# A change to a kernel

A Trainium2 kernel in raw Bass. Each change is traced through the code before it is run; then its result is given, and at the end why.

## The inputs

The reference program's inputs, by name, type and shape:

~~~text
x: float32 [128, 32, 256]
cond_2048: float32 [128, 256]
L0_cond_W_ih: float32 [256, 768]
L0_cond_W_hh: float32 [256, 768]
L0_cond_b_ih: float32 [768]
L0_cond_b_hh: float32 [768]
L0_ffn_w_gate_up: float32 [2048, 256]
L0_ffn_w_proj: float32 [256, 1024]
~~~

## The kernel

This version passes the check below. Parts that the changes do not touch are left out, as marked.

~~~python
from contextlib import ExitStack
import concourse.bass as bass
from concourse import mybir
ALU = mybir.AluOpType
ACT = mybir.ActivationFunctionType
F32 = mybir.dt.float32
F32R = mybir.dt.float32r
BF16 = mybir.dt.bfloat16
P = 128
KD = 2
GS = 4
QG = 64
EPS = 2.0 ** -23
RING = 4
LEAD = 8
SR = 12
XR = 24
PE_BEFORE = [["C6", "G0", "in", "C7", "U0", "G1", "S", "n"], ["G2", "U2", "in", "D0"],
             ["G4", "U4", "in", "D2"], ["G6", "U6", "in", "G7", "D4", "U7"]]
PE_AFTER = [["U1"], ["n", "G3", "U3", "D1"], ["n", "G5", "U5", "D3"], ["n", "D5"]]
PE_ONSET = [["G0", "in", "U0"], ["n", "G1", "U1"]]
PE_FIRST = [["G6", "U6", "in", "G7", "U7"], ["n", "D4", "D5"]]
PE_LAST = [["G6", "U6", "G7", "D4", "U7"], ["D5"]]
# ... lines 24 to 30 stand in the diff
    B, T, D = x.shape
    H = w_proj_t.shape[0]
    HT = H // P
    NG = T // GS
    G3 = 3 * D
    assert B == P and D == KD * P and HT == 8 and w_gate_up_t.shape[1] == 2 * H and GS == 4
    with ExitStack() as ctx:
        def sb(name, shape, dt=F32):
# ... lines 39 to 41 left out
        def sem(name):
            return ctx.enter_context(nc.semaphore(name))
# ... lines 44 to 46 left out
        ps_out = psum("ps_out", [P, GS, D])
        ps_t = psum("ps_t", [P, 512])
        ps_hT = ps_t[:, 0:D].rearrange("p (k b) -> p k b", k=KD)
        ps_sq = ps_t[:, D:D + GS]
        x_ring = sb("x_ring", [P, XR, D])
        xT_all = sb("xT_all", [P, KD, T, P])
        cT = sb("cT", [P, KD, P])
        xT_hi = sb("xT_hi", [P, 2, KD, P], F32R)
        xT_lo = sb("xT_lo", [P, 2, KD, P], F32R)
        wi_hi = sb("wi_hi", [P, KD, G3], F32R)
        wi_lo = sb("wi_lo", [P, KD, G3], F32R)
        wh_hi = sb("wh_hi", [P, KD, G3], F32R)
        wh_lo = sb("wh_lo", [P, KD, G3], F32R)
# ... lines 60 to 63 left out
        ones = sb("ones", [P, 1])
# ... lines 65 to 73 left out
        st_hi = sb("st_hi", [P, KD, SR, P], F32R)
        st_lo = sb("st_lo", [P, KD, SR, P], F32R)
        wguT = sb("wguT", [P, KD, 2 * H], F32R)
        wpT = sb("wpT", [P, HT, D], F32R)
# ... lines 78 to 83 left out
        sg, gsg, hid, hid_sq = (work[:, 2 * i:2 * i + 2, :] for i in range(4))
        hid_hi = sb("hid_hi", [P, RING, 512], F32R)
        hid_lo = sb("hid_lo", [P, RING, 512], F32R)
        sq_sum = sb("sq_sum", [P, 512])
        ms = sb("ms", [P, GS])
        inv = sb("inv", [P, GS])
        minus_half = sb("minus_half", [P, GS])
        o_st = sb("o_st", [P, GS, D])
        wi, wh = (work[:, 4 * i:4 * i + 3, :].rearrange("p j c -> p (j c)")
                  .rearrange("p (k n) -> p k n", k=KD) for i in range(2))
        raw = x_ring[:].rearrange("p t d -> p (t d)")
        wgu = raw[:, 0:KD * 2 * H].rearrange("p (k n) -> p k n", k=KD)
        wpj = raw[:, KD * 2 * H:KD * 2 * H + HT * D].rearrange("p (j d) -> p j d", j=HT)
# ... lines 97 to 100 left out
        b_hi = hid_lo[0:2, 0:2, :].rearrange("p j c -> p (j c)")
        N_IN, RZ, N_HID = slice(0, D), slice(D, 3 * D), slice(3 * D, 4 * D)
        GATES = (slice(0, D), slice(2 * D, G3), slice(D, 2 * D))
        bias_part = work[:, 3, :]
        ld_x0, ld_x1, ld_x2, ld_x4, ld_xr, ld_x, ld_c, ld_cT, ld_b = (
            sem(n) for n in ("ld_x0", "ld_x1", "ld_x2", "ld_x4", "ld_xr", "ld_x", "ld_c", "ld_cT", "ld_b"))
        ld_wi, ld_wh = ([sem(f"{n}_{gate}") for gate in "rnz"] for n in ("ld_wi", "ld_wh"))
        ld_bias_n, ld_bias_rz = sem("ld_bias_n"), sem("ld_bias_rz")
        ld_w = [sem(f"ld_w{i}") for i in range(6)]
        zeroed, consts, warm_ok = sem("zeroed"), sem("consts"), sem("warm_ok")
        wi_hi_ok, wi_ok, wh_hi_ok, wh_ok = sem("wi_hi_ok"), sem("wi_ok"), sem("wh_hi_ok"), sem("wh_ok")
        b_zero_ok, b_sum_ok, b_hi_ok, b_split_ok = (sem(n) for n in ("b_zero_ok", "b_sum_ok", "b_hi_ok", "b_split_ok"))
        bias_ok = sem("bias_ok")
        q_sum = sem("q_sum")
        q_abs_ok, q_sign_ok, q_mean_ok = sem("q_abs_ok"), sem("q_sign_ok"), sem("q_mean_ok")
        q_scale_ok, q_diff_ok, q_keep_ok = sem("q_scale_ok"), sem("q_diff_ok"), sem("q_keep_ok")
        q_mag_ok, q_kept_ok, q_signed_ok, q_w_ok = (
            sem(n) for n in ("q_mag_ok", "q_kept_ok", "q_signed_ok", "q_w_ok"))
        r_sum, rz_sum, n_sum, hT = sem("r_sum"), sem("rz_sum"), sem("n_sum"), sem("hT")
        r_ok, rz_ok, n_ok, h_hi, x_hi = (sem(n) for n in ("r_ok", "rz_ok", "n_ok", "h_hi", "x_hi"))
# ... lines 121 to 127 stand in the diff
        sg_ok, hid_hi_ok, hid_sq_ok = sem("sg_ok"), sem("hid_hi_ok"), sem("hid_sq_ok")
        gsg_ok, hid_ok, hid_lo_ok = sem("gsg_ok"), sem("hid_ok"), sem("hid_lo_ok")
        sq_added, sq_last, lo_last = sem("sq_added"), sem("sq_last"), sem("lo_last")
        limb_1, limb_2, limb_3, rest_1 = (sem(n) for n in ("limb_1", "limb_2", "limb_3", "rest_1"))
        down, sq_tok, ms_ok, inv_ok, o_last, o_ok, stored = (
            sem(n) for n in ("down", "sq_tok", "ms_ok", "inv_ok", "o_last", "o_ok", "stored"))
        rows_read = sem("rows_read")
        def early(t):
# ... lines 136 to 141 left out
        halves = (slice(0, P), slice(P, 2 * P))
        hT_early = (ps_t[:, 0:P], ps_ffn[:, 1, 0:P])
        def in_limbs(G):
            return G <= NG - 2
        limbs = [q[:, 0, :] for q in (q_mean, q_kept, q_scale)]
        def product(G, j, kind):
            return 2 * HT * G + 2 * j + ("gate", "up").index(kind)
        FIRST_ALONE = 2 * HT * (NG - 2)
        def product_bank(p):
            if p < FIRST_ALONE:
                return ps_ffn[:, p % 3, :]
            turn = (p - FIRST_ALONE) % 4
            return ps_rz[:] if turn == 0 else ps_ffn[:, (FIRST_ALONE + turn - 1) % 3, :]
        def gate_bank(G, j):
            return product_bank(product(G, j, "gate"))
        def up_bank(G, j):
            return product_bank(product(G, j, "up"))
        def last_tile(half):
# ... lines 160 to 165 stand in the diff
            first = GS * G % SR
            return parts[:, k, first:first + GS, :].rearrange("p s b -> p (s b)")
        units = [("gu", 0), ("gu", HT), ("pj", 0), ("gu", 4), ("gu", HT + 4), ("pj", 4)]
        NU = len(units)
        def unit_part(u, gate_up, proj):
            kind, r = units[u]
            if kind == "gu":
                return gate_up[:, :, r * P:(r + 4) * P]
            return proj[:, r:r + 4, :].rearrange("p j d -> p (j d)").rearrange("p (a c) -> p a c", a=2)
        q_sums = ps_out[:].rearrange("p s d -> p (s d)").rearrange("p (a c) -> p a c", a=2)
        block = ctx.enter_context(nc.Block())
        @block.sync
        def _(sp):
# ... lines 179 to 181 left out
            def load_unit(u):
                kind, r = units[u]
                cols = slice(r * P, (r + 4) * P)
                to, src = (wgu[:, :, cols], gu[:, :, cols]) if kind == "gu" else (wpj[:, r:r + 4], pj[:, r:r + 4])
                sp.dma_start(to, src).then_inc(ld_w[u], 16)
            def load_gate(i):
                for to, w, landed in ((wi, w_ih, ld_wi), (wh, w_hh, ld_wh)):
                    sp.dma_start(to[:, :, GATES[i]],
                                 w.rearrange("(k p) n -> p k n", p=P)[:, :, GATES[i]]).then_inc(landed[i], 16)
            def load_inputs(first, last, landed):
                sp.dma_start(xT_all[:, :, first:last, :], xt[:, :, first:last, :]).then_inc(landed, 16)
# ... lines 193 to 212 left out
            for G in range(NG - 1):
                sp.wait_ge(o_ok, G + 1)
                sp.dma_start(out[:, bass.ts(G, GS), :], o_st[:]).then_inc(stored, 16)
                if G == (T - XR) // GS - 1:
                    sp.dma_start(x_ring[:, 0:T - XR, :], x[:, XR:T, :]).then_inc(ld_x, 16)
            for first, last in ((0, 2), (2, 3)):
                sp.wait_ge(o_last, last)
                sp.dma_start(out[:, T - GS + first:T - GS + last, :], o_st[:, first:last, :]).then_inc(stored, 16)
            sp.wait_ge(stored, 16 * (NG + 2))
        @block.gpsimd
        def _(pool):
            nc.gpsimd.memset(q_ones[:], 0.0).then_inc(zeroed, 1)
            nc.gpsimd.memset(ident[:], 0.0).then_inc(zeroed, 1)
            nc.gpsimd.memset(ones[:], 1.0).then_inc(consts, 1)
            nc.gpsimd.memset(minus_half[:], -0.5).then_inc(consts, 1)
# ... lines 228 to 233 left out
                nc.gpsimd.memset(block_ones, 1.0).then_inc(consts, 1)
            pool.wait_ge(consts, 5)
            nc.gpsimd.memset(ones_b[:], 1.0).then_inc(consts, 1)
            def input_lo(t):
                pool.wait_ge(x_hi, t + 1)
                if t > 1:
                    pool.wait_ge(r_ok, min(t, LEAD))
# ... lines 241 to 251 stand in the diff
                pool.wait_ge(q_signed_ok, u)
                nc.gpsimd.tensor_tensor(q_kept[:], q_keep[:], q_mag, ALU.mult).then_inc(q_kept_ok, 1)
            def signed(u):
                pool.wait_ge(q_kept_ok, u + 1)
                pool.wait_ge(q_sign_ok, u + 1)
                if u:
                    pool.wait_ge(q_w_ok, u)
                nc.gpsimd.tensor_tensor(q_signed[:], q_kept[:], q_sign[:, u % 2], ALU.mult).then_inc(q_signed_ok, 1)
            for t in range(1, LEAD + 2):
# ... lines 261 to 267 left out
                if LEAD - 3 < t < LEAD:
                    pool.wait_ge(ld_bias_rz, 32)
                    cols = slice(0, D) if t == LEAD - 2 else slice(D, 2 * D)
                    nc.gpsimd.tensor_tensor(bias[:, 0, cols], bias[:, 0, cols], bias_part[:, cols],
                                            ALU.add).then_inc(bias_ok, 1)
            def low_part(G, j):
                pool.wait_ge(hid_hi_ok, 8 * G + j + 1)
                nc.gpsimd.tensor_tensor(hid_lo[:, j % RING], hid[:, j % 2], f32(hid_hi[:, j % RING]),
                                        ALU.subtract).then_inc(hid_lo_ok, 1)
            def add_square(G, j):
                pool.wait_ge(hid_sq_ok, 8 * G + j + 1)
                if j > 1:
                    pool.wait_ge(sq_added, 7 * G + j - 1)
                nc.gpsimd.tensor_tensor(sq_sum[:], sq_sum[:], hid_sq[:, j % 2],
                                        ALU.add).then_inc(sq_added, 1)
            def tile(G, j):
                n = 8 * G + j
                if j == HT - 1 and in_limbs(G):
# ... lines 286 to 293 stand in the diff
                if j:
                    add_square(G, j)
            def finish(G):
                pool.wait_ge(ms_ok, G + 1)
                nc.gpsimd.tensor_tensor(inv[:], ms[:], minus_half[:], ALU.pow).then_inc(inv_ok, 1)
            for G in range(NG):
                alone = G >= NG - 2
                if G:
                    tile(G - 1, 7)
                    if not alone:
                        finish(G - 1)
                for j in range(HT - 1):
                    if alone and j == 0:
                        pool.wait_ge(limb_3, G)
# ... lines 308 to 314 stand in the diff
                act.wait_ge(r_sum, t + 1)
                nc.scalar.activation(rz[:, 0:D], rz_bank(t)[:, 0:D], ACT.Sigmoid).then_inc(r_ok, 1)
            def z_gate(t):
                act.wait_ge(rz_sum, t + 1)
                nc.scalar.activation(z_early, rz_bank(t)[:, D:2 * D], ACT.Sigmoid).then_inc(rz_ok, 1)
            def rz_gates(t):
                act.wait_ge(rz_sum, t + 1)
# ... lines 322 to 333 left out
            def state_hi(t):
                act.wait_ge(hT, t + 1)
                nc.scalar.copy(state(st_hi, t), ps_hT).then_inc(h_hi, 1)
            def state_hi_early(t):
                for k, (read, done) in enumerate(((hT_left, h_hi_left), (hT, h_hi))):
                    act.wait_ge(read, t + 1)
                    nc.scalar.copy(state(st_hi, t)[:, k], hT_early[k]).then_inc(done, 1)
# ... lines 341 to 345 left out
            def hidden_hi(G, j):
                act.wait_ge(hid_ok, 8 * G + j + 1)
                nc.scalar.copy(hid_hi[:, j % RING], hid[:, j % 2]).then_inc(hid_hi_ok, 1)
            def hidden_square(G, j):
                if j == 0:
                    if G >= NG - 2:
                        act.wait_ge(limb_3, G)
                    elif G:
                        act.wait_ge(sq_tok, G)
                    nc.scalar.activation(sq_sum[:], hid[:, 0], ACT.Square).then_inc(hid_sq_ok, 1)
                    return
                if j >= 3:
                    act.wait_ge(sq_added, 7 * G + j - 2)
                elif G:
                    act.wait_ge(sq_added, 7 * G)
                nc.scalar.activation(hid_sq[:, j % 2], hid[:, j % 2], ACT.Square).then_inc(hid_sq_ok, 1)
# ... lines 362 to 364 left out
            def last_silu(half):
                cols, gate_to, _, n = last_tile(half)
                act.wait_ge(gate, n)
                nc.scalar.activation(sg[:, 1, cols], gate_to, ACT.Sigmoid).then_inc(sg_ok, 1)
            def last_hi(half):
                cols, _, _, n = last_tile(half)
                act.wait_ge(hid_ok, n)
                nc.scalar.copy(hid_hi[:, RING - 1, cols], hid[:, 1, cols]).then_inc(hid_hi_ok, 1)
            def last_square(half):
                cols, _, _, n = last_tile(half)
                act.wait_ge(hid_ok, n)
                act.wait_ge(sq_added, 7 * NG - 2)
                nc.scalar.activation(hid_sq[:, 1, cols], hid[:, 1, cols], ACT.Square).then_inc(sq_last, 1)
            def first_limb(G):
                act.wait_ge(sq_added, 7 * (G + 1))
                if G:
                    act.wait_ge(sq_tok, G)
                else:
                    act.wait_ge(q_scale_ok, NU)
                nc.scalar.copy(limbs[0], sq_sum[:]).then_inc(limb_1, 1)
            def second_limb(G):
# ... lines 386 to 388 left out
                nc.scalar.copy(limbs[1], sq_sum[:]).then_inc(limb_2, 1)
# ... lines 390 to 398 left out
            def first_signs(half):
                signs = nc.scalar.activation(q_sign[:, 0, half], unit_part(0, wgu, wpj)[:, half], ACT.Sign)
                if half == 1:
                    signs.then_inc(q_sign_ok, 1)
            def q_weights(u):
                act.wait_ge(q_signed_ok, u + 1)
                nc.scalar.copy(unit_part(u, wguT, wpT), q_signed[:]).then_inc(q_w_ok, 1)
# ... lines 406 to 410 left out
            def w_ih_hi(i):
                act.wait_ge(ld_wi[i], 16)
                nc.scalar.copy(wi_hi[:, :, GATES[i]], wi[:, :, GATES[i]]).then_inc(wi_hi_ok, 1)
            def w_hh_hi(i):
                act.wait_ge(ld_wh[i], 16)
                nc.scalar.copy(wh_hi[:, :, GATES[i]], wh[:, :, GATES[i]]).then_inc(wh_hi_ok, 1)
            xt = x_t.rearrange("(k p) t b -> p k t b", p=P)
            act.dma_start(xT_all[:, :, 0:1, :], xt[:, :, 0:1, :]).then_inc(ld_x0, 16)
            act.dma_start(cT[:], cond_t.rearrange("(k p) b -> p k b", p=P)).then_inc(ld_cT, 16)
            act.wait_ge(consts, 1)
# ... lines 421 to 432 stand in the diff
                u, odd = divmod(t, 2)
                if t:
                    r_gate(t)
                if odd:
                    q_abs_of(u + 1)
                elif u >= 2:
                    q_weights(u - 2)
# ... lines 440 to 448 left out
                elif odd:
                    q_signs(u)
                elif t:
# ... lines 452 to 462 left out
                elif t < LEAD - 1:
# ... lines 464 to 467 left out
            for t in range(LEAD, T):
                g, s = divmod(t, GS)
                G = g - LEAD // GS
# ... lines 471 to 497 left out
                squares = G and s == 0
                if squares:
# ... lines 500 to 505 left out
                if squares:
# ... lines 507 to 509 left out
                if s < 3 and not squares:
# ... lines 511 to 529 left out
            G = NG - 1
# ... lines 531 to 541 left out
            act.wait_ge(o_last, GS)
            act.dma_start(out[:, T - 1, :], o_st[:, GS - 1, :]).then_inc(stored, 16)
        @block.vector
        def _(dve):
            def reset(t):
                dve.wait_ge(r_ok if early(t) else rz_ok, t + 1)
                dve.wait_ge(n_sum, t + 1)
                nc.vector.tensor_tensor(r_hn[:], rz[:, 0:D], n_bank(t)[:, D:2 * D], ALU.mult).then_inc(r_hn_ok, 1)
            def candidate(t):
                dve.wait_ge(r_hn_ok, t + 1)
                nc.vector.tensor_tensor(n_pre[:], r_hn[:], n_bank(t)[:, 0:D], ALU.add).then_inc(n_pre_ok, 1)
            def kept_state(t):
                if early(t):
                    dve.wait_ge(rz_ok, t + 1)
                nc.vector.tensor_tensor(zh[:], z_early if early(t) else rz[:, D:2 * D], h_nat[:, (t + 1) % 2, :],
                                        ALU.mult).then_inc(zh_ok, 1)
            def new_state(t):
                dve.wait_ge(n_ok, t + 1)
                dve.wait_ge(zh_ok, t + 1)
                nc.vector.scalar_tensor_tensor(out=zm_n[:], in0=rz[:, D:2 * D], scalar=1.0, in1=n_act[:],
                                               op0=ALU.subtract, op1=ALU.mult).then_inc(zm_n_ok, 1)
                dve.wait_ge(zm_n_ok, t + 1)
                nc.vector.tensor_tensor(h_nat[:, t % 2, :], zh[:], zm_n[:], ALU.subtract).then_inc(h_ok, 1)
            def new_state_early(t):
                dve.wait_ge(n_ok, t + 1)
                dve.wait_ge(zh_ok, t + 1)
                nc.vector.scalar_tensor_tensor(out=zm_n_early, in0=z_early, scalar=1.0, in1=n_act[:],
                                               op0=ALU.subtract, op1=ALU.mult).then_inc(zm_n_ok, 1)
                dve.wait_ge(zm_n_ok, t + 1)
                for c, done in zip(halves, (h_left, h_ok)):
                    nc.vector.tensor_tensor(h_nat[:, t % 2, c], zh[:, c], zm_n_early[:, c],
                                            ALU.subtract).then_inc(done, 1)
            def first_new_state():
                dve.wait_ge(n_ok, 1)
                dve.wait_ge(ld_c, 16)
                nc.vector.tensor_tensor(zh[:], h_nat[:, 1, :], n_act[:], ALU.subtract).then_inc(zh_ok, 1)
                dve.wait_ge(rz_ok, 1)
                dve.wait_ge(zh_ok, 1)
                nc.vector.tensor_tensor(zm_n_early, z_early, zh[:], ALU.mult).then_inc(zm_n_ok, 1)
                dve.wait_ge(zm_n_ok, 1)
                for c, done in zip(halves, (h_left, h_ok)):
                    nc.vector.tensor_tensor(h_nat[:, 0, c], zm_n_early[:, c], n_act[:, c], ALU.add).then_inc(done, 1)
            def state_lo_early(t):
                for k, (read, done) in enumerate(((h_hi_left, h_lo_left), (h_hi, h_lo))):
                    dve.wait_ge(read, t + 1 + k)
                    nc.vector.tensor_tensor(state(st_lo, t)[:, k], hT_early[k], f32(state(st_hi, t)[:, k]),
                                            ALU.subtract).then_inc(done, 1)
            def state_lo(t):
                dve.wait_ge(h_hi, t + 2)
                nc.vector.tensor_tensor(state(st_lo, t), ps_hT, f32(state(st_hi, t)),
                                        ALU.subtract).then_inc(h_lo, 1)
            def input_lo(t):
                dve.wait_ge(x_hi, t + 1)
                nc.vector.tensor_tensor(xT_lo[:, t % 2], xT_all[:, :, t, :], f32(xT_hi[:, t % 2]),
                                        ALU.subtract).then_inc(x_lo, 1)
            def gated(G, j):
                dve.wait_ge(sg_ok, 8 * G + j + 1)
                nc.vector.tensor_tensor(gsg[:, j % 2], sg[:, j % 2], gate_bank(G, j),
                                        ALU.mult).then_inc(gsg_ok, 1)
            def hidden(G, j):
                n = 8 * G + j
                dve.wait_ge(gsg_ok, n + 1)
                dve.wait_ge(up, n + 1)
                if n >= 2:
                    dve.wait_ge(hid_sq_ok, n - 1)
                    dve.wait_ge(hid_lo_ok, n - 1)
                nc.vector.tensor_tensor(hid[:, j % 2], gsg[:, j % 2], up_bank(G, j),
                                        ALU.mult).then_inc(hid_ok, 1)
            def mean_square(G):
# ... lines 611 to 616 stand in the diff
                dve.wait_ge(ld_x, 16 if GS * G < XR else 32)
# ... lines 618 to 625 stand in the diff
                    if G == NG - 1:
                        last.then_inc(o_last, 1)
                    elif G >= NG - 3 and s == 1:
                        last.then_inc(rows_read, 1)
                if G < NG - 1:
                    last.then_inc(o_ok, 1)
            def last_gated(half):
                cols, gate_from, _, n = last_tile(half)
                dve.wait_ge(sg_ok, n)
                nc.vector.tensor_tensor(gsg[:, 1, cols], sg[:, 1, cols], gate_from, ALU.mult).then_inc(gsg_ok, 1)
            def last_hidden(half):
                cols, _, up_from, n = last_tile(half)
                dve.wait_ge(gsg_ok, n)
                dve.wait_ge(up, n)
                dve.wait_ge(hid_sq_ok, HT * NG - 2)
                dve.wait_ge(hid_lo_ok, HT * NG - 2)
                nc.vector.tensor_tensor(hid[:, 1, cols], gsg[:, 1, cols], up_from, ALU.mult).then_inc(hid_ok, 1)
            def last_lo(half):
                cols, _, _, n = last_tile(half)
                dve.wait_ge(hid_hi_ok, n)
                nc.vector.tensor_tensor(hid_lo[:, RING - 1, cols], hid[:, 1, cols], f32(hid_hi[:, RING - 1, cols]),
                                        ALU.subtract).then_inc(lo_last, 1)
            def first_rest(G):
                dve.wait_ge(limb_1, G + 1)
                nc.vector.tensor_tensor(sq_sum[:], sq_sum[:], limbs[0], ALU.subtract).then_inc(rest_1, 1)
            def third_limb(G):
                dve.wait_ge(limb_2, G + 1)
                dve.wait_ge(rest_1, G + 1)
                nc.vector.tensor_tensor(limbs[2], sq_sum[:], limbs[1], ALU.subtract).then_inc(limb_3, 1)
# ... lines 655 to 657 left out
            def difference(u):
                dve.wait_ge(q_scale_ok, u + 1)
                nc.vector.tensor_tensor(q_diff, q_scale[:], q_abs[:, u % 2], ALU.subtract).then_inc(q_diff_ok, 1)
            def kept(u, halves=(0, 1)):
# ... lines 662 to 664 left out
                p = slice(halves[0], halves[-1] + 1)
# ... lines 666 to 668 left out
            def magnitude(u):
# ... lines 670 to 672 left out
                nc.vector.tensor_tensor(q_mag, q_abs[:, u % 2], q_diff, ALU.add).then_inc(q_mag_ok, 1)
            def quantised(u):
# ... lines 675 to 677 left out
                nc.vector.tensor_tensor(q_kept[:], q_keep[:], q_mag, ALU.mult).then_inc(q_kept_ok, 1)
            def signed(u):
# ... lines 680 to 683 left out
                nc.vector.tensor_tensor(q_signed[:], q_kept[:], q_sign[:, u % 2], ALU.mult).then_inc(q_signed_ok, 1)
# ... lines 685 to 688 left out
            nc.vector.tensor_scalar(neg_ones[:], ident[:], 0.0, -1.0, ALU.mult, ALU.add)
            dve.wait_ge(ld_b, 32)
            nc.vector.tensor_tensor(b_all[:, RZ], b_all[:, RZ], b_rows[:, 0:2 * D], ALU.add).then_inc(b_sum_ok, 1)
# ... lines 692 to 695 left out
            nc.vector.scalar_tensor_tensor(out=b_split[0:2, :], in0=f32(b_hi), scalar=ident[0:2, 1:2], in1=b_all,
                                           op0=ALU.mult, op1=ALU.subtract).then_inc(b_split_ok, 1)
            def w_ih_lo(i):
                dve.wait_ge(wi_hi_ok, i + 1)
                cols = GATES[i]
                nc.vector.tensor_tensor(wi_lo[:, :, cols], wi[:, :, cols], f32(wi_hi[:, :, cols]),
                                        ALU.subtract).then_inc(wi_ok, 1)
            def w_hh_lo(i):
                dve.wait_ge(wh_hi_ok, i + 1)
# ... lines 705 to 714 stand in the diff
            state_lo_early(0)
            for t in range(1, LEAD):
                u, odd = divmod(t, 2)
                reset(t)
                candidate(t)
                kept_state(t)
                new_state_early(t)
                if t == 1:
                    scales(0)
                elif t == 2:
                    magnitude(0)
                elif t == 3:
                    difference(1)
                elif not odd:
                    scales(u)
                elif t < LEAD - 1:
# ... lines 731 to 737 left out
                elif t == 2:
                    quantised(0)
                    scales(1)
                elif t == 3:
                    kept(1)
                    magnitude(1)
                elif not odd:
                    difference(u)
                    kept(u, (0,) if t < LEAD - 2 else (0, 1))
                elif t < LEAD - 1:
# ... lines 748 to 751 left out
            for t in range(LEAD, T):
                g, s = divmod(t, GS)
                G = g - LEAD // GS
                last = g == NG - 1
                squares = G and s == 0
# ... lines 757 to 768 left out
                if squares:
# ... lines 770 to 786 left out
                if squares:
                    third_limb(G - 1)
                    hidden(G, 0)
                    mean_square(G - 1)
# ... lines 791 to 794 left out
                if s == 0 and not squares:
# ... lines 796 to 808 left out
                if squares:
# ... lines 810 to 812 left out
            for G in (NG - 2, NG - 1):
# ... lines 814 to 816 left out
                gated(G, 1)
                third_limb(G - 1)
                hidden(G, 1)
                mean_square(G - 1)
                gated(G, 2)
                rows_out(G - 1)
                hidden(G, 2)
# ... lines 824 to 836 stand in the diff
            def hi_passes(dst, hi, w_hi, w_lo, cols):
                for k in range(KD):
                    pe.matmul(dst, hi[:, k, :], w_hi[:, k, cols], start=False, stop=False, skip_group_check=True)
                    pe.matmul(dst, hi[:, k, :], w_lo[:, k, cols], start=False, stop=False, skip_group_check=True)
            def lo_pass(dst, lo, w_hi, cols, stop):
                for k in range(KD):
                    mm = pe.matmul(dst, lo[:, k, :], w_hi[:, k, cols], start=False, stop=stop and k == KD - 1,
                                   skip_group_check=True)
                return mm
            def bias_rows(dst, cols, start):
                return pe.matmul(dst, neg_ones[:], b_split[:, cols], start=start, stop=False, skip_group_check=True)
# ... lines 848 to 852 left out
            def input_rz(t):
# ... lines 854 to 859 left out
                dst, cols = rz_bank(t), slice(0, 2 * D)
                hi_passes(dst, xT_hi[:, t % 2], wi_hi, wi_lo, cols)
                lo_pass(dst, xT_lo[:, t % 2], wi_hi, cols, False)
            def input_n_part(t, part):
                if t > 3 and part == 0:
                    pe.wait_ge(n_seed, t - 3)
                dst, cols, hi, lo = n_bank(t)[:, 0:D], slice(2 * D, G3), xT_hi[:, t % 2], xT_lo[:, t % 2]
                for x_part, w, k in (((hi, wi_hi, part), (hi, wi_lo, part)) if part < 2
                                     else ((lo, wi_hi, 0), (lo, wi_hi, 1))):
                    pe.matmul(dst, x_part[:, k, :], w[:, k, cols], start=False, stop=False, skip_group_check=True)
            def input_n(t):
                if t > 3:
                    pe.wait_ge(n_seed, t - 3)
                dst, cols = n_bank(t)[:, 0:D], slice(2 * D, G3)
                hi_passes(dst, xT_hi[:, t % 2], wi_hi, wi_lo, cols)
                lo_pass(dst, xT_lo[:, t % 2], wi_hi, cols, False)
            def state_product(t):
                hi, lo = state(st_hi, t - 1), state(st_lo, t - 1)
                cols = slice(0, D if early(t) else 2 * D)
                dst = rz_bank(t)[:, cols]
                if early(t - 1):
                    for k, ok in ((0, h_hi_left), (1, h_hi)):
                        pe.wait_ge(ok, t + k)
                        for w in (wh_hi, wh_lo):
                            pe.matmul(dst, hi[:, k, :], w[:, k, cols], start=False, stop=False, skip_group_check=True)
                    for k, ok in ((0, h_lo_left), (1, h_lo)):
                        pe.wait_ge(ok, t)
                        mm = pe.matmul(dst, lo[:, k, :], wh_hi[:, k, cols], start=False, stop=k == KD - 1,
                                       skip_group_check=True)
                    mm.then_inc(r_sum if early(t) else rz_sum, 1)
                else:
                    pe.wait_ge(h_hi, t + 1)
                    hi_passes(dst, hi, wh_hi, wh_lo, cols)
                    pe.wait_ge(h_lo, t)
                    lo_pass(dst, lo, wh_hi, cols, True).then_inc(rz_sum, 1)
                hid = n_bank(t)[:, D:2 * D]
                hi_passes(hid, hi, wh_hi, wh_lo, slice(2 * D, G3))
                lo_pass(hid, lo, wh_hi, slice(2 * D, G3), True).then_inc(n_sum, 1)
                if early(t):
                    cols = slice(D, 2 * D)
                    pe.wait_ge(r_ok, t + 1)
                    hi_passes(rz_bank(t)[:, cols], hi, wh_hi, wh_lo, cols)
                    lo_pass(rz_bank(t)[:, cols], lo, wh_hi, cols, True).then_inc(rz_sum, 1)
            def transpose_state(t):
                pe.wait_ge(h_ok, t + 1)
                if t % GS == 0 and t > LEAD:
                    pe.wait_ge(ms_ok, (t - LEAD) // GS)
                for k in range(KD):
                    mm = pe.transpose(ps_hT[:, k, :], h_nat[:, t % 2, k * P:(k + 1) * P], ident[:])
                mm.then_inc(hT, 1)
            def hidden_product(bank, G, row_tile, signal):
                for k in range(KD):
                    w = wguT[:, k, row_tile * P:(row_tile + 1) * P]
                    for i, part in enumerate((st_hi, st_lo)):
                        mm = pe.matmul(bank, w, group_state(part, G, k),
                                       start=(k == 0 and i == 0), stop=(k == KD - 1 and i == 1))
                mm.then_inc(signal, 1)
            def bank_free(p):
                q = p - (3 if p < FIRST_ALONE else 4)
                if q >= 0 and p != FIRST_ALONE:
                    pe.wait_ge(hid_ok if q % 2 else gsg_ok, q // 2 + 1)
            def gate_product(G, j):
                if G == 0 and j in (0, 4):
                    pe.wait_ge(q_w_ok, 1 if j == 0 else 4)
                if j == 0:
                    pe.wait_ge(h_hi, GS * (G + 1) + 1)
                    pe.wait_ge(h_lo, GS * (G + 1))
                bank_free(product(G, j, "gate"))
                hidden_product(gate_bank(G, j), G, j, gate)
            def up_product(G, j):
# ... lines 930 to 932 left out
                hidden_product(up_bank(G, j), G, HT + j, up)
            def down_product(G, j):
# ... lines 935 to 937 left out
                elif j == 0 and G >= NG - 2:
                    first_down(G)
                    return
                elif j == 0:
                    pe.wait_ge(o_ok, G)
                for part, ok in ((hid_hi, hid_hi_ok), (hid_lo, hid_lo_ok)):
                    pe.wait_ge(ok, 8 * G + j + 1)
                    for s in range(GS):
                        mm = pe.matmul(ps_out[:, s, :], part[:, j % RING, s * P:(s + 1) * P], wpT[:, j, :],
                                       start=(j == 0 and s % 2 == 0 and part is hid_hi),
                                       stop=(j == HT - 1 and part is hid_lo), skip_group_check=True)
                if j == HT - 1:
                    mm.then_inc(down, 1)
            def first_down(G):
                pe.wait_ge(hid_hi_ok, 8 * G + 1)
                pe.wait_ge(hid_lo_ok, 8 * G + 1)
                for steps in ((0, 1), (2, 3)):
                    if steps[0]:
                        pe.wait_ge(o_ok, G)
                    else:
                        pe.wait_ge(rows_read, G - (NG - 3))
                    for part in (hid_hi, hid_lo):
                        for s in steps:
                            pe.matmul(ps_out[:, s, :], part[:, 0, s * P:(s + 1) * P], wpT[:, 0, :],
                                      start=s % 2 == 0 and part is hid_hi, stop=False, skip_group_check=True)
            def token_squares(G):
# ... lines 964 to 970 left out
                else:
                    pe.wait_ge(sq_added, 7 * (G + 1))
                    parts, one = [sq_sum[:]], ones[:]
                if G:
                    pe.wait_ge(ms_ok, G)
                for s in range(GS):
                    for i, part in enumerate(parts):
                        mm = pe.matmul(ps_sq[:, s:s + 1], part[:, s * P:(s + 1) * P], one,
                                       start=i == 0, stop=i == len(parts) - 1)
                mm.then_inc(sq_tok, 1)
            def last_product(half, kind):
                cols, gate_to, up_to, _ = last_tile(half)
                if half == "a":
                    bank_free(product(NG - 1, HT - 1, kind))
                elif kind == "up":
                    pe.wait_ge(gsg_ok, HT * NG - 1)
                row_tile = HT - 1 if kind == "gate" else 2 * HT - 1
                for k in range(KD):
                    w = wguT[:, k, row_tile * P:(row_tile + 1) * P]
                    for i, part in enumerate((st_hi, st_lo)):
# ... lines 991 to 1026 stand in the diff
                if u:
                    pe.wait_ge(q_mean_ok, u)
                for a in halves:
                    mm = pe.matmul(q_sums[:, a], q_ones[:], q_abs[:, u % 2, a, :], start=True, stop=True)
                if 1 in halves:
                    mm.then_inc(q_sum, 1)
            def ffn_item(G, item):
# ... lines 1034 to 1041 stand in the diff
                    gate_product(G, int(which))
                elif kind == "U":
                    up_product(G, int(which))
                elif kind == "D":
                    down_product(G, int(which))
                elif kind == "C":
                    down_product(G - 1, int(which))
                else:
                    token_squares(G - 1)
            def busy(count):
                for _ in range(count):
                    pe.matmul(ps_ffn[:, 2, :], q_keep[:, 0, 0:P], q_keep[:, 0, :], start=True, stop=True)
            def first_input(i, dst):
                cols = GATES[i]
                pe.wait_ge(wi_hi_ok, i + 1)
                for part in (xT_hi, xT_lo):
                    if part is xT_lo and i == 0:
                        pe.wait_ge(x_lo_early, 1)
# ... lines 1060 to 1069 stand in the diff
            def first_state(i, dst, summed):
                hi, lo = state(st_hi, -1), state(st_lo, -1)
                cols = GATES[i]
                pe.wait_ge(wh_hi_ok, i + 1)
                for part in (hi, lo):
                    if part is lo and i == 0:
                        pe.wait_ge(c_lo, 1)
# ... lines 1077 to 1083 stand in the diff
                mm.then_inc(summed, 1)
            pe.wait_ge(warm_ok, 1)
            busy(12)
            pe.wait_ge(consts, 5)
            pe.wait_ge(b_split_ok, 1)
            seed_rz(0)
            first_input(0, ps_rz[:, 0:D])
            first_state(0, ps_rz[:, 0:D], r_sum)
# ... lines 1092 to 1097 left out
            for t in range(LEAD):
# ... lines 1099 to 1102 left out
                elif t == 2:
                    q_group_sums(1)
                elif t and t % 2 == 0:
# ... lines 1106 to 1117 left out
            for t in range(LEAD, T):
                g, s = divmod(t, GS)
                G = g - LEAD // GS
# ... lines 1121 to 1125 left out
                if s == 3 and g == NG - 1:
# ... lines 1127 to 1132 left out
                for item in before:
                    if item == "in":
                        input_rz(t + 1)
                    elif item == "n":
                        input_n(t + 1)
                    elif G or item[0] not in "CS":
# ... lines 1139 to 1147 left out
            for item in PE_ALONE:
                ffn_item(NG - 2, item)
            for item in PE_END:
                ffn_item(NG - 1, item)
# ... lines 1152 to 1155 left out
def kernel(**inputs):
# ... lines 1157 to 1162 left out
    for i, (name, axes) in enumerate(_INS):
        a = _np.ascontiguousarray(_np.transpose(inputs[name], axes))
        arrays[f"in_{i}_{name}_dram"] = a
        args.append(nc.dram_tensor(f"in_{i}_{name}_dram", a.shape, _mybir.dt.from_np(a.dtype), kind="ExternalInput").ap())
# ... lines 1167 to 1173 left out
~~~

## The check

Each version is built for the chip and then run in the instruction-level simulator with its race detector on. The run must end, and the outputs must be finite and agree with the reference within bounds. A version can fail by a data race, a semaphore race, a deadlock, NaN or inf, wrong values, a read of memory that it has not written, or a refusal by the build. The simulator fills memory that was never written with NaN and refuses most reads of bytes that still belong to an earlier tile. The race detector takes semaphore waits and drains, with what follows from them, as order. Queue order serves between TensorE's matmuls and transposes, except in the row-tile case below; on another engine it does not order a compute instruction's write after an earlier compute instruction's read, whatever the distance. It also counts as data races, when nothing orders them, two engines on one PSUM bank and 32-partition quadrant, reads included; two matmuls from different row tiles of one tiling mode into one bank and quadrant; and two Pool instructions in which different Q7 cores both read or both write the same 16 partitions, the cores being counted from each operand's start partition. A wait on an engine's compute instruction covers its earlier compute instructions. Most reads of SBUF or PSUM bytes last written under another tensor's name are refused, padding included.

## Change 1, to the kernel above

~~~diff
--- before.py
+++ after.py
@@ -24,7 +24,7 @@
 PE_ALONE = ["G0", "C6", "U0", "G1", "U1", "C7", "G2", "U2", "S", "G3", "U3", "G4", "D0", "D1", "U4", "D2", "G5",
             "U5", "D3", "G6", "U6", "D4", "G7", "U7", "D5"]
 PE_END = ["G0", "C6", "U0", "G1", "U1", "C7", "G2", "U2", "S", "G3", "U3", "G4", "D0", "D1", "U4", "D2", "G5",
-          "U5", "D3", "G6", "U6", "D4", "Ga", "Ua", "Gb", "Ub", "D5", "Ta", "T6", "Tb", "E0", "E2"]
+          "U5", "D3", "G6", "U6", "D4", "Ga", "Ua", "Gb", "Ub", "D5", "H6", "T0", "T2", "Ta", "Tb", "L0", "L1", "L2", "L3"]
 def f32(ap):
     return ap.bitcast(F32)
 def gru_ffn(nc, x, x_t, cond, cond_t, w_ih, w_hh, b_ih, b_hh, w_gate_up_t, w_proj_t, out):
@@ -121,7 +121,7 @@
         x_lo_early, c_lo = sem("x_lo_early"), sem("c_lo")
         rz_seed, n_seed = sem("rz_seed"), sem("n_seed")
         h_left, hT_left, h_hi_left, h_lo_left = (sem(n) for n in ("h_left", "hT_left", "h_hi_left", "h_lo_left"))
-        wi_z_ok = sem("wi_z_ok")
+        wh_z_ok = sem("wh_z_ok")
         r_hn_ok, n_pre_ok, zh_ok, zm_n_ok, h_ok, h_lo, x_lo = (
             sem(n) for n in ("r_hn_ok", "n_pre_ok", "zh_ok", "zm_n_ok", "h_ok", "h_lo", "x_lo"))
         gate, up = sem("gate"), sem("up")
@@ -160,6 +160,7 @@
             cols = slice(0, 2 * P) if half == "a" else slice(2 * P, 4 * P)
             banks = (gate_bank(NG - 1, HT - 1), up_bank(NG - 1, HT - 1)) if half == "a" else (ps_n[:], ps_rz[:])
             return cols, banks[0][:, cols], banks[1][:, cols], HT * NG + (half == "b")
+        last_sq = (ps_sq[:, 0:2], up_bank(NG - 1, HT - 2)[:, 0:2])
         def state(parts, t):
             return parts[:, :, t % SR, :]
         def group_state(parts, G, k):
@@ -241,11 +242,9 @@
                 nc.gpsimd.tensor_tensor(xT_lo[:, t % 2], xT_all[:, :, t, :], f32(xT_hi[:, t % 2]),
                                         ALU.subtract).then_inc(x_lo_early, 1)
             input_lo(0)
-            pool.wait_ge(h_hi, 1)
-            nc.gpsimd.tensor_tensor(state(st_lo, -1), cT[:], f32(state(st_hi, -1)), ALU.subtract).then_inc(c_lo, 1)
-            pool.wait_ge(wi_hi_ok, 3)
-            nc.gpsimd.tensor_tensor(wi_lo[:, :, GATES[2]], wi[:, :, GATES[2]], f32(wi_hi[:, :, GATES[2]]),
-                                    ALU.subtract).then_inc(wi_z_ok, 1)
+            pool.wait_ge(wh_hi_ok, 3)
+            nc.gpsimd.tensor_tensor(wh_lo[:, :, GATES[2]], wh[:, :, GATES[2]], f32(wh_hi[:, :, GATES[2]]),
+                                    ALU.subtract).then_inc(wh_z_ok, 1)
             def quantised(u):
                 pool.wait_ge(q_mag_ok, u + 1)
                 pool.wait_ge(q_keep_ok, u + 1)
@@ -286,8 +285,12 @@
                     add_square(G, j)
                     low_part(G, j)
                     return
+                if n == NG * HT - 3:
+                    add_square(G, j)
+                    return
                 if n == NG * HT - 2:
                     add_square(G, j)
+                    pool.wait_ge(hid_lo_ok, n)
                     low_part(G, j)
                     return
                 low_part(G, j)
@@ -308,7 +311,10 @@
                     tile(G, j)
                     if alone and j == 0:
                         finish(G - 1)
-            finish(NG - 1)
+            for half in range(2):
+                pool.wait_ge(ms_ok, NG + half)
+                cols = slice(2 * half, 2 * half + 2)
+                nc.gpsimd.tensor_tensor(inv[:, cols], ms[:, cols], minus_half[:, cols], ALU.pow).then_inc(inv_ok, 1)
         @block.scalar
         def _(act):
             def r_gate(t):
@@ -421,12 +427,15 @@
             nc.scalar.activation(table[:], ones[:], ACT.Sigmoid)
             act.wait_ge(ld_x0, 16)
             input_hi(0)
+            w_ih_hi(0)
             act.wait_ge(ld_cT, 16)
             nc.scalar.copy(state(st_hi, -1), cT[:]).then_inc(h_hi, 1)
-            for i in range(3):
-                w_ih_hi(i)
-                w_hh_hi(i)
+            w_hh_hi(0)
+            w_ih_hi(1)
+            w_hh_hi(1)
             r_gate(0)
+            w_ih_hi(2)
+            w_hh_hi(2)
             act.wait_ge(ld_x1, 16)
             input_hi(1)
             for t in range(LEAD):
@@ -611,6 +620,10 @@
                 dve.wait_ge(sq_tok, G + 1)
                 nc.vector.tensor_scalar(ms[:], ps_sq, 1.0 / H, EPS, ALU.mult,
                                         ALU.add).then_inc(ms_ok, 1)
+            def last_mean(half):
+                dve.wait_ge(sq_tok, NG + half)
+                nc.vector.tensor_scalar(ms[:, 2 * half:2 * half + 2], last_sq[half], 1.0 / H, EPS, ALU.mult,
+                                        ALU.add).then_inc(ms_ok, 1)
             def rows_out(G):
                 dve.wait_ge(down, G + 1)
                 dve.wait_ge(inv_ok, G + 1)
@@ -618,8 +631,9 @@
                 if G:
                     dve.wait_ge(stored, 16 * G)
                 for s in range(GS):
-                    if G == NG - 1 and s == 2:
-                        dve.wait_ge(down, NG + 1)
+                    if G == NG - 1:
+                        dve.wait_ge(down, NG + s)
+                        dve.wait_ge(inv_ok, NG + (s > 1))
                     last = nc.vector.scalar_tensor_tensor(
                         out=o_st[:, s, :], in0=ps_out[:, s, :], scalar=inv[:, s:s + 1],
                         in1=x_ring[:, (GS * G + s) % XR, :], op0=ALU.mult, op1=ALU.add)
@@ -705,10 +719,13 @@
                 cols = GATES[i]
                 nc.vector.tensor_tensor(wh_lo[:, :, cols], wh[:, :, cols], f32(wh_hi[:, :, cols]),
                                         ALU.subtract).then_inc(wh_ok, 1)
-            for i in range(2):
-                w_ih_lo(i)
-                w_hh_lo(i)
-            w_hh_lo(2)
+            w_ih_lo(0)
+            dve.wait_ge(h_hi, 1)
+            nc.vector.tensor_tensor(state(st_lo, -1), cT[:], f32(state(st_hi, -1)), ALU.subtract).then_inc(c_lo, 1)
+            w_hh_lo(0)
+            w_ih_lo(1)
+            w_hh_lo(1)
+            w_ih_lo(2)
             reset(0)
             candidate(0)
             first_new_state()
@@ -824,13 +841,18 @@
                 for j in range(3, HT if G < NG - 1 else HT - 1):
                     gated(G, j)
                     hidden(G, j)
+            dve.wait_ge(hid_hi_ok, HT * NG - 2)
+            dve.wait_ge(hid_lo_ok, HT * NG - 3)
+            nc.vector.tensor_tensor(hid_lo[:, 5 % RING], hid[:, 1], f32(hid_hi[:, 5 % RING]),
+                                    ALU.subtract).then_inc(hid_lo_ok, 1)
             last_gated("a")
             last_hidden("a")
             last_gated("b")
             last_hidden("b")
             last_lo("a")
+            last_mean(0)
             last_lo("b")
-            mean_square(NG - 1)
+            last_mean(1)
             rows_out(NG - 1)
         @block.tensor
         def _(pe):
@@ -991,36 +1013,35 @@
                         mm = pe.matmul(gate_to if kind == "gate" else up_to, w, group_state(part, NG - 1, k)[:, cols],
                                        start=(k == 0 and i == 0), stop=(k == KD - 1 and i == 1))
                 mm.then_inc(gate if kind == "gate" else up, 1)
-            def down_part(part, ok, j, steps):
+            def down_part(part, ok, j, s):
                 if j == HT - 1 and part is hid_lo:
-                    pe.wait_ge(lo_last, 1 if steps[0] == 0 else 2)
+                    pe.wait_ge(lo_last, 1 + (s > 1))
                 else:
-                    pe.wait_ge(ok, 8 * (NG - 1) + j + 1 + (j == HT - 1 and steps[0] > 0))
+                    pe.wait_ge(ok, 8 * (NG - 1) + j + 1 + (j == HT - 1 and s > 1))
+                return pe.matmul(ps_out[:, s, :], part[:, j % RING, s * P:(s + 1) * P], wpT[:, j, :],
+                                 start=False, stop=part is hid_lo and j == HT - 1, skip_group_check=True)
+            def last_high():
+                for s in range(GS):
+                    down_part(hid_hi, hid_hi_ok, HT - 2, s)
+            def last_row(s):
+                down_part(hid_hi, hid_hi_ok, HT - 1, s)
+                down_part(hid_lo, hid_lo_ok, HT - 2, s)
+                down_part(hid_lo, hid_lo_ok, HT - 1, s).then_inc(down, 1)
+            def last_squares(part):
+                steps = (0, 1) if part in ("0", "a") else (2, 3)
+                first = part in ("0", "2")
+                if part == "0":
+                    pe.wait_ge(ms_ok, NG - 1)
+                    pe.wait_ge(sq_added, 7 * NG - 1)
+                elif part == "2":
+                    pe.wait_ge(hid_ok, HT * NG - 1)
+                else:
+                    pe.wait_ge(sq_last, 1 if part == "a" else 2)
+                squares = sq_sum[:] if first else hid_sq[:, 1]
                 for s in steps:
-                    mm = pe.matmul(ps_out[:, s, :], part[:, j % RING, s * P:(s + 1) * P], wpT[:, j, :],
-                                   start=False, stop=part is hid_lo and j == HT - 1, skip_group_check=True)
-                return mm
-            def last_down(s):
-                steps = (s, s + 1)
-                for j in (6, 7):
-                    down_part(hid_hi, hid_hi_ok, j, steps)
-                    mm = down_part(hid_lo, hid_lo_ok, j, steps)
-                mm.then_inc(down, 1)
-            def last_squares(part):
-                if part == "a":
-                    pe.wait_ge(ms_ok, NG - 1)
-                    pe.wait_ge(sq_last, 1)
-                elif part == "b":
-                    pe.wait_ge(sq_last, 2)
-                else:
-                    pe.wait_ge(sq_added, 7 * NG - 1)
-                squares = sq_sum[:] if part == "6" else hid_sq[:, 1]
-                for s in {"a": (0, 1), "b": (2, 3)}.get(part, range(GS)):
-                    mm = pe.matmul(ps_sq[:, s:s + 1], squares[:, s * P:(s + 1) * P], ones[:],
-                                   start=(s == 0 and part == "a"),
-                                   stop=part == "b" or (part == "6" and s < 2),
-                                   skip_group_check=True)
-                if part == "b":
+                    mm = pe.matmul(last_sq[s // 2][:, s % 2:s % 2 + 1], squares[:, s * P:(s + 1) * P], ones[:],
+                                   start=first and s % 2 == 0, stop=not first, skip_group_check=True)
+                if not first:
                     mm.then_inc(sq_tok, 1)
             def q_group_sums(u, halves=(0, 1)):
                 pe.wait_ge(q_abs_ok, u + 1)
@@ -1034,8 +1055,10 @@
                 kind, which = item[0], item[1:]
                 if kind == "T":
                     last_squares(which)
-                elif kind == "E":
-                    last_down(int(which))
+                elif kind == "H":
+                    last_high()
+                elif kind == "L":
+                    last_row(int(which))
                 elif which in ("a", "b"):
                     last_product(which, "gate" if kind == "G" else "up")
                 elif kind == "G":
@@ -1060,10 +1083,7 @@
                     for k in range(KD):
                         pe.matmul(dst, part[:, 0, k, :], wi_hi[:, k, cols], start=False, stop=False,
                                   skip_group_check=True)
-                if i < 2:
-                    pe.wait_ge(wi_ok, i + 1)
-                else:
-                    pe.wait_ge(wi_z_ok, 1)
+                pe.wait_ge(wi_ok, i + 1)
                 for k in range(KD):
                     pe.matmul(dst, xT_hi[:, 0, k, :], wi_lo[:, k, cols], start=False, stop=False,
                               skip_group_check=True)
@@ -1077,7 +1097,10 @@
                     for k in range(KD):
                         pe.matmul(dst, part[:, k, :], wh_hi[:, k, cols], start=False, stop=False,
                                   skip_group_check=True)
-                pe.wait_ge(wh_ok, i + 1)
+                if i < 2:
+                    pe.wait_ge(wh_ok, i + 1)
+                else:
+                    pe.wait_ge(wh_z_ok, 1)
                 for k in range(KD):
                     mm = pe.matmul(dst, hi[:, k, :], wh_lo[:, k, cols], start=False, stop=k == KD - 1,
                                    skip_group_check=True)
~~~

### Trace

**Step 1, hunks in order.**
- `PE_END`: the tail becomes `D5, H6, T0, T2, Ta, Tb, L0..L3`.
- Semaphore `wi_z_ok` gives way to `wh_z_ok`.
- `last_sq`: two PSUM places, in `ps_t` and in `up_bank(NG-1, 6)`.
- Pool start: `c_lo` leaves; the z part of `wh_lo` replaces that of `wi_lo`.
- Pool `tile`: last group's j=5 low part dropped; j=6 gains a `hid_lo_ok` wait.
- Pool end: `inv` in two halves, `ms_ok` NG and NG+1.
- ACT start: weight copies reordered around `r_gate(0)`.
- DVE: `last_mean`, new waits in `rows_out`, start order, low part of j=5, tail order.
- PE: `down_part` per row, `last_high`, `last_row`, `last_squares`, dispatch.
- PE: `first_input` waits `wi_ok` for all i; `first_state` waits `wh_z_ok` at i=2.

**Step 2, start-up: can the new order lock?** ACT does `input_hi(0)`, `w_ih_hi(0)`, state copy (`h_hi` 1), `w_hh_hi(0)`, `w_ih_hi(1)`, `w_hh_hi(1)`, then `r_gate(0)`, which waits `r_sum` 1. The PE needs for that `wi_hi_ok` 1, `x_lo_early` 1, `wi_ok` 1, `wh_hi_ok` 1, `c_lo` 1 and `wh_ok` 1. DVE gives `wi_ok` 1, then `c_lo` after `h_hi` 1, then `wh_ok` 1. None of them needs `r_gate(0)`. DVE's next pair need `wi_hi_ok` 2 and `wh_hi_ok` 2, both issued ahead of `r_gate(0)`. Then `w_ih_lo(2)` waits `wi_hi_ok` 3, after `r_gate(0)`. No cycle appears.

**Step 3, start-up counts.** `wi_ok` now reaches 3 on DVE, and `pe.wait_ge(wi_ok, i + 1)` asks 3 at most. `wh_ok` reaches 2 and is asked for 2 at most by `if i < 2`. Pool waits `wh_hi_ok` 3 before it writes the z columns of `wh_lo`; the PE waits `wh_z_ok` 1 before reading them. Both operands are SBUF, so Pool may take them. Whether left-out lines wait on these semaphores is not visible.

**Step 4, low part of j=5 on DVE.** Let n = 8(NG-1)+j. Pool's j=4 brings `hid_lo_ok` to 8NG-3. DVE issues after `hidden(NG-1, 6)`, which asks `hid_lo_ok` n-1 = 8NG-3, so it does not depend on j=5. DVE then waits `hid_hi_ok` 8NG-2 (j=5 copied) and `hid_lo_ok` 8NG-3, and raises it to 8NG-2. Pool's j=6 waits `hid_lo_ok` n = 8NG-2, then gives 8NG-1. The increments from two engines are therefore chained, which closes the semaphore-race question.

Slot 1 of `hid_lo` was read by `D1`. In `PE_END`, `D1` precedes `U5`, and the j=5 hidden waits `up` for `U5`; that covers the overwrite. `D5` asks `hid_lo_ok` 8NG-2, met by DVE. `last_hidden("a")` overwrites `hid[:, 1]` only after `hid_lo_ok` 8NG-2 and `hid_sq_ok` 8NG-2.

**Step 5, sums of squares.** Pool still adds j=1..6, giving `sq_added` 7(NG-1)+6 = 7NG-1, which `T0` asks for. Is the bank for rows 2 and 3 free? Product offset for (NG-1, up 6) from FIRST_ALONE is 16+13 = 29, turn 1, bank `ps_ffn[FIRST_ALONE % 3]`. Half a of tile 7 has offsets 30 and 31, turns 2 and 3, the other two `ps_ffn` banks; half b uses `ps_n` and `ps_rz`. The last reader is `hidden(NG-1, 6)`, raising `hid_ok` to 8NG-1, and `T2` waits `hid_ok` HT*NG-1. It is free.

`T0` waits `ms_ok` NG-1, so `mean_square(NG-2)` has read `ps_sq`. Flags: row 0 starts and clears the bank's bits, row 1 without start overwrites its own clear column. `Ta` then adds `hid_sq[:, 1]`. The PSUM page of the Trainium skill gives bits per quadrant and column, so these disjoint columns are sound. The same holds for rows 2 and 3.

**Step 6, means and powers.** `sq_tok` is NG-1 after `S`, NG after `Ta`, NG+1 after `Tb`; `last_mean(half)` waits NG+half. `ms_ok` becomes NG and NG+1, which Pool awaits. `inv_ok` becomes NG and NG+1. `rows_out` asks NG for s=0,1 and NG+1 for s=2,3. The overwrite of `inv` follows `rows_out(NG-2)`, earlier on DVE than `last_mean`. `last_mean(0)` reads `ps_t` while `Tb` writes a `ps_ffn` bank: different banks.

**Step 7, rows out against the last rows on PE.** `down` counts one per group: `C7` makes NG-1. `last_row(s)` ends in `.then_inc(down, 1)`, so `L0` gives NG, `L1` NG+1, `L2` NG+2, `L3` NG+3.

`rows_out(NG-1)` waits for s=0 `down` NG+0, that is `L0` alone, then reads `in0=ps_out[:, 0, :]`. Layout: `ps_out = psum("ps_out", [P, GS, D])` with D = 256 fp32, 1 KiB a row, so rows 0 and 1 share one 2 KiB bank and rows 2 and 3 the next. The start flags `s % 2 == 0` and `q_sums`, which gives one matmul 512 columns, agree with that alignment.

Meanwhile the PE issues `L1`, three matmuls into `ps_out[:, 1, :]`, the same bank on all 128 partitions. Does anything hold DVE's row 0 until `L1` ends? Its waits are `down` NG, `inv_ok` NG, `ld_x` and `stored`. `inv_ok` NG stems from `Ta`, ahead of `L0`; the preceding `last_mean(1)` stems from `Tb`, also ahead of `L0`. Does anything hold `L1` until DVE has read row 0? `L1` waits `hid_hi_ok` 8NG, `hid_lo_ok` 8NG-1 and `lo_last` 1, and DVE's `last_lo("a")` is earlier than the read. Nothing orders the pair.

The removed code signalled `down` once per pair of rows and waited NG+1 at s=2, so each bank was finished before its read. Now s=2 waits NG+2 while `L3` writes row 3 in the second bank: the same overlap again. Row 1 against `L2` is harmless, the banks differing.

**Step 8, remaining tail.** `H6` and `last_row` together cover hi 6, hi 7, lo 6 and lo 7 for every row. `hid_hi_ok` for s=2,3 at j=7 asks 8NG+1, given by `last_hi("b")`. Values would be complete on a timely schedule.

**Step 9, weighing.** Start-up, the shifted low part and the split squares hold on the printed lines. The fault met is in the last `rows_out`: the VectorE read of `ps_out` row 0 and the TensorE write of row 1 are unordered in one bank and quadrant, which the check counts as a data race. The PSUM page states the same collision even for disjoint columns. The missing order is present on every schedule. The forecast is a data race by PSUM bank conflict.

Verdict before the run: it fails with a data race (chance of passing: 4 in 100).

### Result

The version failed with a data race.

~~~text
PsumBankConflict: PSUM bank conflict (core 0): DVE READ(ps_out) and the earlier PE WRITE(ps_out) both use PSUM bank 5, partitions 0-31, and nothing orders them: the earlier instruction is PE instruction #2045 and engine DVE is only synchronized with PE instructions through #2042.
Prior Instruction I-5148 :  PE Matmult wait:S[lo_last]>=1 out=[dt.float32@ps_out_set+256:[[1024, 128], [1, 256]]] in=[dt.float32r@wpT_set+1792:[[2048, 128], [1, 256]], dt.float32r@hid_lo_set+1664:[[2048, 128], [1, 128]]] start_tensor_calc=False stop_tensor_calc=True tile_size=(128, 128) tile_position=(0, 0)  update:S[down]++1
Current Instruction I-2518 : DVE TensorScalarPtr wait:S[inv_ok]>=8 out=[dt.float32@o_st_set:[[1024, 128], [1, 256]]] in=[dt.float32@ps_out_set:[[1024, 128], [1, 256]], dt.float32@inv_set:[[4, 128], [1, 1]], dt.float32@x_ring_set+1024:[[6144, 128], [1, 256]]] op0=AluOpType.mult reverse0=False op1=AluOpType.add reverse1=False apply_transpose=False is_tensor_scalar_addr=False is_scalar_tensor_tensor=True is_tensor_tensor_scan=False negate_second_output=False  update:S[o_last]++1
~~~

## Trying a fix

Step 7 found this fault. PE instruction #2045, the write at ps_out_set+256 with S[down]++1, closes row 1; the DVE read of row 0 in bank 5 is synchronized only through #2042, the end of row 0. Each wait must cover both rows of its bank, rows 2 and 3 included.

~~~diff
--- before.py
+++ after.py
@@ -633,5 +633,5 @@
                 for s in range(GS):
                     if G == NG - 1:
-                        dve.wait_ge(down, NG + s)
+                        dve.wait_ge(down, NG + 1 + 2 * (s > 1))
                         dve.wait_ge(inv_ok, NG + (s > 1))
                     last = nc.vector.scalar_tensor_tensor(
~~~

Rows 0 and 1 now wait for NG + 1, the end of L1, and rows 2 and 3 for NG + 3, the end of L3, so no matmul is left in a bank when VectorE reads it. The largest count equals the NG - 1 + 4 increments, and no PE item waits for these reads, so no lock arises. L2 and L3 use the other bank while rows 0 and 1 are read. The remaining risk is a start-up fault resting on left-out lines. Chance of passing: 88 in 100.

The patched version passed the check.

The pass confirms that waiting for both rows of a bank removes the reported pair, and that the check found no second fault behind it; the patched version was not run on a chip. It cures the fault with a real order. It gives up the overlap of a row's read with its partner row's matmuls, so the counts after `L0` and `L2` release no read. Signalling `down` once per pair of rows, with the waits lowered to match, would also do.

## Why change 1 failed

The deciding rule is in the check and in the Trainium skill's PSUM page: two engines may not touch one bank and quadrant together, disjoint columns included. Before the change, one `down` count per pair of rows finished each bank before its first read. The page reports a hardware error and wrong read data on trn2, so on a chip an overlap could bring both.

The trace in hindsight. The forecast was right, and step 7 decided it. The message confirms row 1 against row 0. Row 3 against row 2, also named there, was not reported; the patched version orders it too. That version keeps the start-up order, the j=5 low part on DVE and the split squares, so the check accepts them together. Step 3 left open whether unseen lines wait on the moved start-up semaphores; the pass shows no failure there.

To carry over. When a completion count is split so that a reader may start on part of a PSUM tensor, compare the part's bytes with the 2 KiB bank: the reader must also be ordered against matmuls still to come in the rest of that bank on the same 32-partition quadrants.
